# A change to a kernel

A Trainium2 kernel in raw Bass. Each change is traced through the code before it is run; then its result is given, and at the end why.

## The inputs

From the reference program:

~~~python
kernel_name = 'mk_gps_d1_gnn_r8_f9cb1d'
~~~

The reference program's inputs, by name, type and shape:

~~~text
x: float32 [1250, 1024]
src: int32 [40000]
dst: int32 [40000]
L0_gnn_W: float32 [1024, 1024]
L0_gnn_b: float32 [1024]
L0_mix_Wq: float32 [1024, 1024]
L0_mix_bq: float32 [1024]
L0_mix_Wk: float32 [1024, 1024]
L0_mix_bk: float32 [1024]
L0_mix_Wv: float32 [1024, 1024]
L0_mix_bv: float32 [1024]
L0_mix_Wo: float32 [1024, 1024]
L0_mix_bo: float32 [1024]
L0_ffn_clip_x: float32 [1]
L0_ffn_clip_down: float32 [1]
L0_ffn_w_gate: float32 [352, 1024]
L0_ffn_w_up: float32 [352, 1024]
L0_ffn_w_down: float32 [1024, 352]
~~~

## The kernel

This version passes the check below. Parts that the changes do not touch are left out, as marked.

~~~python
from contextlib import ExitStack
import concourse.bass as bass
from concourse import mybir
ALU = mybir.AluOpType
ACT = mybir.ActivationFunctionType
AX = mybir.AxisListType
F32 = mybir.dt.float32
F16 = mybir.dt.float16
BF16 = mybir.dt.bfloat16
I32 = mybir.dt.int32
U32 = mybir.dt.uint32
U16 = mybir.dt.uint16
P = 128
HALF = 512
N, D = 1250, 1024
T = -(-N // P)
LAST = N - (T - 1) * P
NP = T * P
K = D // P
HEADS, DH = 16, 64
PAIRS = HEADS // 2
E = 40000
EC = 125
C = E // EC
W = 16
WC = W * T
WINDOWS = -(-N // W)
G = 3
GROUPS = -(-C // G)
KV_GROUPS, Q_GROUPS = 4, (20, 16)
GROUPS += (2 * T - 2) * KV_GROUPS + sum(Q_GROUPS) - GROUPS
CP = GROUPS * G
FF = 352
FB = -(-FF // P)
FR = [min(P, FF - P * b) for b in range(FB)]
QMAX = 127.0
MAGIC = 1.5 * 2.0 ** 23
EPS = 1e-5
EB = [(0, P), (P, P), (2 * P, C - 2 * P)]
NCH = [(0, 512), (512, 512), (1024, 256)]
QCH = [(0, 4), (4, 3), (7, 3)]
X_UP = W_UP = 2.0 ** 8
M_UP, H_UP = 2.0 ** 8, 2.0 ** 4
COUNT_MAX = 2048
ROUNDS = -(-(E + 1) // COUNT_MAX)
assert E == EC * C and CP >= C and T == 10
def gps_layer(nc, x, src, dst, gnn_W, gnn_b, Wq, bq, Wk, bk, Wv, bv, Wo, bo,
              clip_x, clip_down, w_gate, w_up, w_down, out):
    with ExitStack() as ctx:
        def sb(name, shape, dt):
            return ctx.enter_context(nc.sbuf_tensor(name, shape, dt))
        def sems(*names):
            return {n: ctx.enter_context(nc.semaphore(n)) for n in names}
        bank = [ctx.enter_context(nc.psum_tensor(f"bank{i}", [P, HALF], F32)) for i in range(8)]
        proj, kv_acc, tp, agg = bank[0:2], bank[2:4], bank[4:6], bank[6:8]
        SLOT = K * HALF
        mem = sb("mem", [P, 8 * SLOT + 11 * D], F32)
        def part(at, *dims, dt=F32):
            size = 1
            for d in dims:
# ... lines 61 to 71 left out
        w16 = [part(slot_at[i % 4], K, 2, HALF, dt=F16) for i in range(8)]
        XIN = 4 * SLOT
        x_in = [part(XIN + i * D, D) for i in range(2)]
        RAW = XIN + 2 * D
        w_raw = [part(0 if i == 1 else RAW, K, HALF) for i in range(8)]
        QT = RAW + SLOT
# ... lines 78 to 83 left out
        XT = QT + T * D
        xT = part(XT, 2 * K, NP, dt=F16)
# ... lines 86 to 97 left out
        at = 2 * D
# ... lines 99 to 118 left out
        counts = sb("counts", [P, NP * T], U16)
# ... lines 120 to 127 left out
        ident = sb("ident", [P, P], F32)
        stats = sb("stats", [P, 2, 6], F32)
        cols = sb("cols", [P, 160], F32)
        col_at = [0]
        def col(n=1):
            col_at[0] += n
            return cols[:, col_at[0] - n:col_at[0]]
# ... lines 135 to 144 left out
        S = sems("consts", "pool_step", "edges_in", "bias_in", "x_in0", "x_in1", "dve_step",
# ... lines 146 to 149 left out
        SE = sems("e_hot", "e_mm")
        SM = sems("wo_in0", "wo_in1", "gb_in", "bo_in", "kvs", "sources", "deg_full", "deg_ready", "dinv", "prod_full",
                  "m_hi", "m_lo", "max_col", "max_T")
        SB = sems("xb_in0", "xb_in1", "x_bias", "a_ready", "mix_full", "agg_full", "mix_moved", "agg_moved",
                  "x2_step", "b_var", "b_rstd", "b_norm", "b_max", "a_more", "a_more_used")
        SF = sems("raw_in0", "raw_in1", "wq_ready", "wT_full", "wT_moved", "diag", "drow_full", "drow")
        SC = sems("clip_in", "c_step", "m_ready", "m_T", "s_row", "s_bc", "exp", "xn", "q1", "q_ready", "qT_full",
                  "qT_moved", "gate_full", "silu", "up_moved", "h_rounded", "hq", "y_full", "y_moved", "y_ready", "stored")
        def over_tiles(eng, tile):
            tile(0, 0, 0)
            tile(1, 1, 0)
            with eng.Fori(1, T // 2 - 1) as t2:
                for par in range(2):
                    tile(2 * t2 + par, par, t2)
            tile(T - 2, 0, T // 2 - 1)
            tile(T - 1, 1, T // 2 - 1)
        def kv_tiles(eng, tile):
            for t in (2, 3):
                tile(0, t, t % 2, t // 2)
            with eng.Fori(2, T // 2 - 1) as t2:
                for par in range(2):
                    tile(0, 2 * t2 + par, par, t2)
            for t in (T - 2, T - 1):
                tile(0, t, t % 2, t // 2)
            for t in (0, 1):
                tile(1, t, t, 0)
            with eng.Fori(1, T // 2) as t2:
                for par in range(2):
                    tile(1, 2 * t2 + par, par, t2)
        def kv_group(s):
            return (s - 2) * KV_GROUPS
        def q_groups(c, q, j):
            n = Q_GROUPS[c] // 8
            extra = Q_GROUPS[c] % 8 // 4
            first = (2 * T - 2) * KV_GROUPS + sum(Q_GROUPS[:c]) + q * (Q_GROUPS[c] // 2)
            at = j * n + j // 2 * extra
            return [(first + at + i, (at + i) % 2) for i in range(n + extra * (j % 2))]
        pieces = [("gu", m, b) for m in range(2) for b in range(FB)] + [("down", k, 0) for k in range(0, K, 2)]
        slots = [(t, i) for t, n in ((0, 2), (1, 0), (T - 2, 0)) for i in range(n, 4)]
        fills_of = [2 if kind == "gu" else FB for kind, _, _ in pieces]
        TILES_OF = [range(c0 // P, (c0 + w) // P) for c0, w in NCH]
        FFN_ORDER = [("quantise", 0), ("quantise", 1), ("products", 0), ("quantise", 2), ("products", 1), ("products", 2)]
        def weights_beside(h, t):
            return {(0, 2): 2, (0, 3): 3, (1, 0): 4, (1, 1): 5}.get((h, t)) if isinstance(t, int) else None
        block = ctx.enter_context(nc.Block())
        @block.sync
        def _(sp):
            halves = [(w, h) for h, ws in ((0, (Wk, Wv)), (1, (Wk, Wv)), (0, (Wq,)), (1, (Wq,)), (0, (gnn_W,)), (1, (gnn_W,)))
                      for w in ws]
            def load_w(i):
                w, h = halves[i]
                for c in range(2):
                    if i >= 2:
                        sp.wait_ge(S["w_lo"], c + 1 if i == 2 else 2 * i - 1 + c)
                    sp.dma_start(w_raw[i][:, 4 * c:4 * c + 4, :],
                                 w.rearrange("(k p) n -> p k n", p=P)[:, 4 * c:4 * c + 4, h * HALF:(h + 1) * HALF]
                                 ).then_inc(S[f"w_in{i}_{c}"], 16)
            def load_x(t, rows=P):
                if t >= 2:
                    sp.wait_ge(S["xT_full"], 2 * t - 2)
                sp.dma_start(x_in[t % 2][0:rows, :], x[t * P:t * P + rows, :]).then_inc(S[f"x_in{t % 2}"], 16)
# ... lines 211 to 235 left out
            def load_wo(n):
                sp.dma_start(wo[n], Wo.rearrange("(k p) n -> p k n", p=P)[:, :, n * HALF:(n + 1) * HALF]).then_inc(SM[f"wo_in{n}"], 16)
# ... lines 238 to 248 left out
            def load_piece(i):
                kind, a, b = pieces[i]
                if i < 2:
                    sp.wait_ge(SM["prod_full"], 2 * PAIRS)
                else:
                    sp.wait_ge(SF["wT_full"], sum(fills_of[:i - 1]))
                if kind == "gu":
                    sp.dma_start(raw[i % 2][0:FR[b], :], (w_gate, w_up)[a][b * P:b * P + FR[b], :]).then_inc(SF[f"raw_in{i % 2}"], 16)
                else:
                    sp.dma_start(raw[i % 2][:, 0:2 * FF].rearrange("p (k i) -> p k i", i=FF),
                                 w_down[a * P:(a + 2) * P, :].rearrange("(k p) i -> p k i", p=P)).then_inc(SF[f"raw_in{i % 2}"], 16)
            LOADS = {0: range(2, 4), 1: range(4, 8), T - 2: range(8, 10)}
            load_piece(0)
            load_piece(1)
            def tile(t, par, t2):
                fixed = isinstance(t, int)
                if fixed and t in LOADS:
                    for i in LOADS[t]:
                        load_piece(i)
                if not (fixed and t >= T - 2):
                    sp.wait_ge(SB["b_max"], t + 1)
                    rows = LAST if fixed and t == T - 3 else P
                    sp.dma_start(x_t[par][0:rows, :], x[bass.ds(P * t + 2 * P, rows), :]).then_inc(SB[f"xb_in{par}"], 16)
            tile(0, 0, 0)
            tile(1, 1, 0)
# ... lines 274 to 280 left out
            def store_out(t, rows):
                sp.wait_ge(SC["y_ready"], 2 * t + 2)
                sp.dma_start(out[bass.ds(P * t, rows), :],
                             x2[0:rows, bass.ds(t, 1), :].rearrange("p a d -> p (a d)")).then_inc(SC["stored"], 16)
            with sp.Fori(0, T - 1) as t:
                store_out(t, P)
# ... lines 287 to 289 left out
        def _(pool):
            pool.memset(ident[:, :], 0.0).then_inc(S["pool_step"], 1)
            pool.memset(counts[:, :].bitcast(U32), 0).then_inc(S["counts_set"], 1)
            pool.wait_ge(S["pool_step"], 1)
            pool.affine_select(out=ident[:, :], in_=ident[:, :], compare_op=ALU.not_equal, fill=1.0, base=0,
                               pattern=[[-1, P]], channel_multiplier=1).then_inc(S["consts"], 1)
            pool.iota(iota_w[:, :, :], [[0, G], [1, WC]], base=0, channel_multiplier=0,
                      allow_small_or_imprecise_dtypes=True).then_inc(S["consts"], 1)
            pool.iota(iota_p[:, :], [[1, P]], base=0, channel_multiplier=0,
                      allow_small_or_imprecise_dtypes=True).then_inc(S["consts"], 1)
            def inverse_deviation(n):
                pool.wait_ge(S["var_ready"], n + 1)
                pool.tensor_tensor(rstd, var_eps, exponent, ALU.pow).then_inc(S["rstd_ready"], 1)
            for n in range(4):
                inverse_deviation(n)
            def one_hot_src(g, i):
                pool.tensor_copy(src_col[0:EC, i, :], loT[0:EC, bass.ds(g * G, G)])
                pool.drain()
                for c in range(G):
                    pool.tensor_scalar(hot_src[0:EC, i, c, :], iota_p[0:EC, :], src_col[0:EC, i, c:c + 1], None,
                                       ALU.is_equal).then_inc(S["hot_src_ready"], 1)
            def after_group(g, i):
                pool.wait_ge(S["adj_mm"], g + 1)
                pool.wait_ge(S["consts"], 3)
                one_hot_src(g + 2, i)
            pool.wait_ge(S["columns"], 2)
            pool.wait_ge(S["consts"], 3)
            one_hot_src(0, 0)
            one_hot_src(1, 1)
            def tile(h, t, par, t2):
                for i in range(KV_GROUPS):
                    after_group(kv_group(T * h + t) + i, i % 2)
                    if i == 1 and h == 0 and not (isinstance(t, int) and t >= T - 2):
                        inverse_deviation(t + 2)
            kv_tiles(pool, tile)
            for c in range(2):
                with pool.Fori(0, 2) as q:
                    for j in range(4):
                        for g, i in q_groups(c, q, j):
                            after_group(g, i)
            pool.wait_ge(SM["deg_ready"], 1)
            pool.tensor_tensor(dinv, dinv, half_neg, ALU.pow).then_inc(SM["dinv"], 1)
# ... lines 332 to 335 left out
            def tile_b(t, par, t2):
                pool.wait_ge(SB[f"xb_in{par}"], 16 * t2 + 16)
                pool.tensor_tensor(x_t[par], x_t[par], bo_b, ALU.add).then_inc(SB["x_bias"], 1)
                pool.wait_ge(SB["b_var"], t + 1)
                pool.tensor_tensor(rstd, var_eps, exponent, ALU.pow).then_inc(SB["b_rstd"], 1)
            over_tiles(pool, tile_b)
        @block.tensor
        def _(pe):
            def transposes(t, par):
                pe.wait_ge(S["ln_done"], t + 1)
                for j in range(2):
                    if not (isinstance(t, int) and t == 0):
                        pe.wait_ge(S["xT_lo"], 2 * t + j - 1)
                        pe.wait_ge(S["xT_hi"], 2 * t + j - 1)
                    for k in range(4):
                        last = pe.transpose(tp[j][:, k * P:(k + 1) * P],
                                            x_in[par][:, (4 * j + k) * P:(4 * j + k + 1) * P], ident[:, :])
                    last.then_inc(S["xT_full"], 1)
            def count_group(g, i):
                pe.wait_ge(S["hot_src_ready"], G * (g + 1))
                pe.wait_ge(S["hot_dst_ready"], g + 1)
                if not (isinstance(g, int) and g < 2):
                    pe.wait_ge(S["adj_added"], G * (g - 1))
                for c in range(G):
                    last = pe.matmul(agg[i][:, c * WC:(c + 1) * WC], hot_src[0:EC, i, c, :], hot_dst[0:EC, i, c, :],
                                     start=(c == 0), stop=True, skip_group_check=True)
                last.then_inc(S["adj_mm"], 1)
            def node_unit(i, t, o, signal, groups=(), wait_weights=False):
                for k in range(K):
                    if wait_weights and k % 4 == 0:
                        pe.wait_ge(S["w_lo"], 2 * i + k // 4 + 1)
                    for a, b in ((0, 0), (0, 1), (1, 0)):
                        last = pe.matmul(o[:, :], xT[:, a * K + k, bass.ds(t * P, P)], w16[i][:, k, b, :],
                                         start=(k == 0 and a == b), stop=(k == K - 1 and a == 1))
                    if k == K - 1:
                        last.then_inc(signal, 1)
                    if k % 4 == 3 and groups:
                        count_group(*groups[k // 4])
            def kv_product(h, t, par):
                s = T * h + t
                fixed = isinstance(t, int)
                rows = LAST if fixed and t == T - 1 else P
                pe.wait_ge(S["k_relu"], s + 1)
                pe.wait_ge(S["kv_evac"], 4 if fixed and s < 2 else 2 * s + 2)
                for p in range(4):
                    last = pe.matmul(kv_acc[h][:, p * P:(p + 1) * P], v_t[par][0:rows, p * P:(p + 1) * P],
                                     k_t[par][0:rows, p * P:(p + 1) * P], start=(fixed and t == 0 and p == 0),
                                     stop=(fixed and t == T - 1), skip_group_check=True)
                last.then_inc(S["kv_done"], 1)
            pe.wait_ge(S["consts"], 1)
            transposes(0, 0)
            pe.wait_ge(S["xT_lo"], 2)
            node_unit(0, 0, proj[0], S["kv_full"], wait_weights=True)
            transposes(1, 1)
            pe.wait_ge(S["xT_lo"], 4)
            node_unit(0, 1, proj[1], S["kv_full"])
            pe.wait_ge(S["edges_ready"], 1)
            for b, (c0, n) in enumerate(EB):
                pe.transpose(agg[0][0:EC, c0:c0 + n], e_dst[0:n, b, :], ident[0:n, 0:n])
                pe.transpose(agg[1][0:EC, c0:c0 + n], e_src[0:n, b, :], ident[0:n, 0:n])
                pe.transpose(tp[0][0:1, c0:c0 + n], e_min[0:n, b:b + 1], ident[0:n, 0:n])
                pe.transpose(tp[1][0:1, c0:c0 + n], e_span[0:n, b:b + 1], ident[0:n, 0:n])
            pe.wait_ge(S["bias_in"], 48)
            pe.transpose(tp[0][:, C:C + K], bq_rows, ident[0:K, 0:K]).then_inc(S["edges_T"], 1)
            pe.wait_ge(S["kv_evac"], 1)
            node_unit(1, 0, proj[0], S["kv_full"], wait_weights=True)
            pe.wait_ge(S["columns"], 5)
            transposes(2, 0)
            pe.wait_ge(S["kv_evac"], 2)
            node_unit(1, 1, proj[1], S["kv_full"])
            kv_product(0, 0, 0)
            def tile(h, t, par, t2):
                s = T * h + t
                fixed = isinstance(t, int)
                groups = [(kv_group(s) + i, i % 2) for i in range(KV_GROUPS)]
                if h == 0:
                    pe.wait_ge(S["xT_lo"], 2 * t + 2)
                pe.wait_ge(S["kv_evac"], 2 * s - 1)
                node_unit(2 * h, t, proj[0], S["kv_full"], groups[0:2], wait_weights=(fixed and t == 0))
                if fixed and t == 0:
                    kv_product(0, T - 1, 1)
                else:
                    kv_product(h, t - 1, 1 - par)
                if h == 0 and not (fixed and t == T - 1):
                    transposes(t + 1, 1 - par)
                pe.wait_ge(S["kv_evac"], 2 * s)
                node_unit(2 * h + 1, t, proj[1], S["kv_full"], groups[2:4], wait_weights=(fixed and t == 0))
            kv_tiles(pe, tile)
            kv_product(1, T - 1, 1)
            def q_blocks(c, q):
                t0, n = QCH[c]
                for j in range(4):
                    pe.wait_ge(S["q_lo"], K * c + 4 * q + j + 1)
                    groups = q_groups(c, q, j) if c < 2 else []
                    for k in range(K):
                        for a, b in ((0, 0), (1, 0), (0, 1)):
                            w_q = w16_q[:, bass.ds(2 * K * q + 2 * k + b, 1), j * P:(j + 1) * P]
                            last = pe.matmul(proj[j % 2][:, 0:n * P], w_q.rearrange("p a n -> p (a n)"),
                                             xT[:, a * K + k, t0 * P:(t0 + n) * P],
                                             start=(k == 0 and a == b), stop=(k == K - 1 and b == 1))
                        if k == K - 1:
                            last.then_inc(S["q_full"], 1)
                        if k in (2, 5, 7):
                            for g, i in groups[k // 3:k // 3 + 1]:
                                count_group(g, i)
            pe.wait_ge(S["kv_evac"], 4 * T)
            pe.wait_ge(S["w_lo"], 12)
            for c in range(2):
                with pe.Fori(0, 2) as q:
# ... lines 445 to 448 left out
            with pe.If(span >= W):
                with pe.Fori(1, WINDOWS) as k:
                    with pe.Fori(0, C) as c:
                        pe.wait_ge(SE["e_hot"], 2 * ((k - 1) * C + c) + 2)
                        pe.matmul(agg[0][:, 0:WC], hot_src[0:EC, 0, 0, :], hot_dst[0:EC, 0, 0, :], start=True,
                                  stop=True).then_inc(SE["e_mm"], 1)
            q_blocks(2, 1)
            def g_tile(h, t, par):
                if not (isinstance(t, int) and h == 0):
                    pe.wait_ge(S["h_lo"], T * h + t - 1)
                node_unit(6 + h, t, proj[par], S["g_full"])
            pe.wait_ge(S["w_lo"], 16)
            pe.wait_ge(S["q_lo"], 3 * K + 2)
            g_tile(0, 0, 0)
            pe.wait_ge(SM["sources"], 1)
            for n in range(T):
                last = pe.matmul(agg[0][:, n:n + 1], sources[:, n * P:(n + 1) * P], ones, start=True, stop=True,
                                 skip_group_check=True)
            last.then_inc(SM["deg_full"], 1)
            pe.wait_ge(SM["max_col"], 1)
            pe.transpose(agg[1][0:1, 0:P], m_col, ident[:, :]).then_inc(SM["max_T"], 1)
            g_tile(0, 1, 1)
            for h in range(2):
# ... lines 472 to 475 left out
            for n in range(2):
                pe.wait_ge(SM[f"wo_in{n}"], 16)
                for p in range(PAIRS):
# ... lines 479 to 483 left out
                    pe.matmul(proj[i % 2][:, :], kvs[:, p, :], wo[n][:, p, :], start=True,
                              stop=True).then_inc(SM["prod_full"], 1)
            fill = [0]
            def piece(i):
                kind, a, b = pieces[i]
                pe.wait_ge(SF["wq_ready"], i + 1)
                for j in range(fills_of[i]):
# ... lines 491 to 493 left out
                    else:
                        pe.wait_ge(S["xT_lo"], 2 * T)
                    o = tp[f % 2]
                    if kind == "gu":
# ... lines 498 to 501 left out
                    else:
                        n = FR[j]
                        for k in range(2):
                            last = pe.transpose(o[0:n, k * P:(k + 1) * P], raw[i % 2][:, k * FF + j * P:k * FF + j * P + n],
                                                ident[:, :])
                    last.then_inc(SF["wT_full"], 1)
                    fill[0] += 1
                if kind == "down":
                    for k in range(2):
                        kk = a + k
                        pe.wait_ge(SF["diag"], kk + 1)
                        pe.matmul(kv_acc[kk // 4][:, (kk % 4) * P:(kk % 4 + 1) * P], ones_m, diag[:, kk % 2, :],
                                  start=(kk % 4 == 0), stop=True, skip_group_check=True).then_inc(SF["drow_full"], 1)
            agg_matmuls = [(s, b) for s in range(T) for b in range(2)]
            def tile_b(t, par, t2):
                fixed = isinstance(t, int)
                def beside(product):
                    if fixed and (t, product) in slots:
                        piece(slots.index((t, product)))
                def aggregate(n, fresh):
                    for s, b in agg_matmuls:
                        last = pe.matmul(agg[n][:, :], a_t[par][:, s, :], h16[:, s, b * D + n * HALF:b * D + (n + 1) * HALF],
                                         start=(fresh and s == 0 and b == 0), stop=(s == T - 1 and b == 1),
                                         skip_group_check=True)
                    return last
                pe.wait_ge(SB["a_ready"], t + 1)
                for n in range(2):
                    if not (fixed and t == 0):
                        pe.wait_ge(SB["agg_moved"], 2 * t - 1 + n)
                    aggregate(n, True).then_inc(SB["agg_full"], 1)
                with pe.If(most > COUNT_MAX):
                    with pe.Fori(0, ROUNDS - 1) as r:
                        pe.wait_ge(SB["a_more"], t * (ROUNDS - 1) + r + 1)
                        aggregate(0, False)
                        aggregate(1, False).then_inc(SB["a_more_used"], 1)
                beside(0)
                beside(1)
                for n in range(2):
# ... lines 540 to 543 left out
                    for k in range(K):
                        for a, b in ((0, 0), (0, 1), (1, 0)):
                            q_k = qT[:, bass.ds(t, 1), a * K + k, :].rearrange("p a n -> p (a n)")
                            last = pe.matmul(proj[n][:, :], q_k, m16[b][:, k, n * HALF:(n + 1) * HALF],
                                             start=(k == 0 and a == b), stop=(k == K - 1 and a == 1))
                    last.then_inc(SB["mix_full"], 1)
                    beside(2 + n)
            pe.wait_ge(SM["max_col"], 2)
            most = pe.value_load(flags[0:1, 1:2], min_val=0, max_val=E + 1)
            over_tiles(pe, tile_b)
            def broadcast(i, b):
                pe.wait_ge(SC["m_ready"], i + 1)
                pe.transpose(bank[b][0:1, 0:P], m_col, ident[:, :]).then_inc(SC["m_T"], 1)
                pe.wait_ge(SC["s_row"], i + 1)
                pe.matmul(bank[b + 1][:, 0:1], ones_r[:, :], row[:, 6:7], start=True, stop=True).then_inc(SC["s_bc"], 1)
            broadcast(0, 2)
            def xq_tile(t, par, first=False):
                pe.wait_ge(SC["q_ready"], t + 1)
                for j in range(2):
                    if not first:
                        pe.wait_ge(SC["qT_moved"], 2 * t + j - 1)
                    for k in range(4):
                        last = pe.transpose(tp[j][:, k * P:(k + 1) * P], q_c[par][:, (4 * j + k) * P:(4 * j + k + 1) * P],
                                            ident[:, :])
                    last.then_inc(SC["qT_full"], 1)
            def gate_up(c):
                c0, w = NCH[c]
                for b in range(FB):
# ... lines 572 to 576 left out
                    for m in range(2):
                        for k in range(K):
                            last = pe.matmul(pair[m][0:n, 0:w], wguT[:, 2 * k + m, b * P:b * P + n],
                                             xqT[:, k, c0:c0 + w], start=(k == 0), stop=(k == K - 1))
                        last.then_inc(SC["gate_full"], 1)
            for what, c in FFN_ORDER:
                if what == "quantise":
# ... lines 584 to 589 left out
            pe.wait_ge(SC["hq"], FB)
            def y_tile(t, par, first=False):
                for n in range(2):
                    if not first:
                        pe.wait_ge(SC["y_moved"], 2 * t + n - 3)
                    for b in range(FB):
                        r = FR[b]
                        last = pe.matmul(bank[2 * par + n + (4 if par else 0)][:, :], hq[0:r, b, bass.ds(t * P, P)],
                                         wdT[0:r, b, n * HALF:(n + 1) * HALF], start=(b == 0), stop=(b == FB - 1))
                    last.then_inc(SC["y_full"], 1)
            y_tile(0, 0, True)
            y_tile(1, 1, True)
# ... lines 602 to 605 left out
        def _(act):
            def xT_high(t):
                for j in range(2):
                    act.wait_ge(S["xT_full"], 2 * t + j + 1)
                    act.wait_ge(S["consts"], 1)
                    act.activation(xT[:, 4 * j:4 * j + 4, bass.ds(t * P, P)], tp[j][:, :].rearrange("p (k n) -> p k n", n=P),
                                   ACT.Copy, scale=X_UP).then_inc(S["xT_hi"], 1)
            def weight_high(i, c):
                act.wait_ge(S[f"w_in{i}_{c}"], 16)
                if i == 2:
                    act.wait_ge(S["w_lo"], 4)
                elif i >= 4:
                    act.wait_ge(S["kv_full"], 4 * T if i >= 6 else 2 * T)
                act.activation(w16[i][:, 4 * c:4 * c + 4, 0, :], w_raw[i][:, 4 * c:4 * c + 4, :], ACT.Copy,
                               scale=W_UP).then_inc(S["w_hi"], 1)
            def relu_k(s, par):
                act.wait_ge(S["kv_evac"], s + 1 if isinstance(s, int) and s < 2 else 2 * s + 1)
                act.activation(k_t[par], k_t[par], ACT.Relu).then_inc(S["k_relu"], 1)
            xT_high(0)
            weight_high(0, 0)
            weight_high(0, 1)
            relu_k(0, 0)
            xT_high(1)
            weight_high(1, 0)
            relu_k(1, 1)
            weight_high(1, 1)
            xT_high(2)
            def tile(h, t, par, t2):
                fixed = isinstance(t, int)
                i = weights_beside(h, t)
                relu_k(T * h + t, par)
                if i:
                    weight_high(i, 0)
                if h == 0 and not (fixed and t == T - 1):
                    xT_high(t + 1)
                if i:
                    weight_high(i, 1)
            kv_tiles(act, tile)
            for c, (t0, n) in enumerate(QCH):
                for m in range(K):
                    o = proj[m % 2][:, 0:n * P]
                    act.wait_ge(S["q_full"], K * c + m + 1)
                    act.activation(o, o, ACT.Relu, bias=bq_c[:, m:m + 1], scale=1.0 / (X_UP * W_UP)).then_inc(S["q_relu"], 1)
                    act.wait_ge(S["q_relu"], K * c + m + 1)
                    act.activation(qT[:, t0:t0 + n, m, :], o.rearrange("p (t n) -> p t n", n=P),
                                   ACT.Copy).then_inc(S["q_hi"], 1)
# ... lines 652 to 654 left out
            for h in range(2):
                with act.Fori(0, T // 2) as t2:
                    for par in range(2):
# ... lines 658 to 660 left out
                        act.activation(h16[:, bass.ds(t, 1), h * HALF:(h + 1) * HALF].rearrange("p a n -> p (a n)"),
                                       proj[par][:, :], ACT.Copy, scale=dinv_up[:, bass.ds(t, 1)]).then_inc(S["h_hi"], 1)
            for i in range(2 * PAIRS):
                n, p = i // PAIRS, i % PAIRS
                act.wait_ge(SM["prod_full"], i + 1)
                act.activation(m16[0][:, p, n * HALF:(n + 1) * HALF], proj[i % 2][:, :], ACT.Copy).then_inc(SM["m_hi"], 1)
            f = 0
            act.wait_ge(SC["c_step"], 1)
# ... lines 669 to 683 left out
            def xq_tile(t):
                for j in range(2):
                    act.wait_ge(SC["qT_full"], 2 * t + j + 1)
                    act.activation(xqT[:, 4 * j:4 * j + 4, bass.ds(t * P, P)],
                                   tp[j][:, :].rearrange("p (k n) -> p k n", n=P), ACT.Identity,
                                   bias=neg_magic).then_inc(SC["qT_moved"], 1)
# ... lines 690 to 707 left out
        def _(dve):
            steps = [0]
            def step(ins):
                steps[0] += 1
                ins.then_inc(S["dve_step"], 1)
                dve.wait_ge(S["dve_step"], steps[0])
            def layernorm(n, par, n2):
                x_n = x_in[par]
                dve.wait_ge(S[f"x_in{par}"], 16 * n2 + 16)
                for h in range(2):
                    dve.bn_stats(stats[:, h, :], x_n[:, h * HALF:(h + 1) * HALF]).then_inc(S["ln_step"], 1)
                dve.drain()
                dve.bn_aggr(mv, stats[:, :, :].rearrange("p a b -> p (a b)")).then_inc(S["ln_step"], 1)
                dve.wait_ge(S["ln_step"], 3 * n + 3)
                dve.tensor_scalar(var_eps, mv[:, 1:2], EPS, None, ALU.add).then_inc(S["var_ready"], 1)
                dve.wait_ge(S["rstd_ready"], n + 1)
                dve.tensor_scalar(x_n, x_n, mv[:, 0:1], rstd, ALU.subtract, ALU.mult).then_inc(S["ln_done"], 1)
            def xT_low(t):
                for j in range(2):
                    dve.wait_ge(S["xT_hi"], 2 * t + j + 1)
                    high, low = [xT[:, a * K + 4 * j:a * K + 4 * j + 4, bass.ds(t * P, P)] for a in range(2)]
                    dve.scalar_tensor_tensor(low, tp[j][:, :].rearrange("p (k n) -> p k n", n=P), X_UP, high, ALU.mult,
                                             ALU.subtract).then_inc(S["xT_lo"], 1)
            def weight_low(i, c):
                dve.wait_ge(S["w_hi"], 2 * i + 1 + c)
                s = slice(4 * c, 4 * c + 4)
                dve.scalar_tensor_tensor(w16[i][:, s, 1, :], w_raw[i][:, s, :], W_UP, w16[i][:, s, 0, :], ALU.mult,
                                         ALU.subtract).then_inc(S["w_lo"], 1)
            def kv_evac(h, t, j, par):
                s = T * h + t
                o, b = ((k_t, bk_b), (v_t, bv_b))[j]
                if isinstance(t, int) and s < 2:
                    dve.wait_ge(S["kv_full"], 2 * j + s + 1)
                    dve.wait_ge(S["bias_in"], 48)
                    acc = proj[s]
                else:
                    if j == 0:
                        dve.wait_ge(S["kv_done"], s - 1)
                    dve.wait_ge(S["kv_full"], 2 * s + j + 1)
                    acc = proj[j]
                dve.scalar_tensor_tensor(o[par], acc[:, :], 1.0 / (X_UP * W_UP), b[:, h * HALF:(h + 1) * HALF],
                                         ALU.mult, ALU.add).then_inc(S["kv_evac"], 1)
            for e in (e_dst, e_src):
                dve.memset(e[EB[2][1]:P, 2, :], 0.0).then_inc(S["scratch_set"], 1)
# ... lines 752 to 755 left out
            step(dve.memset(keyT[:, C:], -1.0))
            step(dve.memset(loT[:, C:], 0.0))
            step(dve.memset(base_row[:, C:], 0))
            dve.nop().then_inc(SC["c_step"], 1)
            dve.nop().then_inc(S["q_lo"], 2)
            dve.nop().then_inc(SB["a_more_used"], 1)
            layernorm(0, 0, 0)
            xT_low(0)
            weight_low(0, 0)
            weight_low(0, 1)
            layernorm(1, 1, 0)
            dve.wait_ge(S["edges_in"], 64)
            dst_i, src_i, tile_i = e_dst.bitcast(I32), e_src.bitcast(I32), e_tmp.bitcast(I32)
            lowest = e_min[:, 0:3].rearrange("p (b a) -> p b a", a=1).broadcast_to([P, 3, EC])
            step(dve.tensor_reduce(e_min[:, 0:3], dst_i, AX.X, ALU.min))
            step(dve.tensor_reduce(e_span[:, 0:3], dst_i, AX.X, ALU.max))
            step(dve.tensor_tensor(e_span[:, 0:3], e_span[:, 0:3], e_min[:, 0:3], ALU.subtract))
            step(dve.tensor_tensor(e_dst, dst_i, lowest, ALU.subtract))
            step(dve.tensor_scalar(tile_i, src_i, 7, None, ALU.logical_shift_right))
            step(dve.scalar_tensor_tensor(e_dst, e_dst, float(T), tile_i, ALU.mult, ALU.add))
            step(dve.tensor_scalar(tile_i, src_i, P - 1, None, ALU.bitwise_and))
            step(dve.tensor_copy(e_src, tile_i))
            dve.nop().then_inc(S["edges_ready"], 1)
            kv_evac(0, 0, 0, 0)
            xT_low(1)
            weight_low(1, 0)
            kv_evac(0, 1, 0, 1)
            weight_low(1, 1)
            dve.wait_ge(S["edges_T"], 1)
            dve.tensor_scalar(base_row[:, 0:C], tp[0][0:1, 0:C], float(T), None, ALU.mult).then_inc(S["columns"], 1)
            dve.tensor_copy(loT[0:EC, 0:C], agg[1][0:EC, 0:C]).then_inc(S["columns"], 1)
            dve.tensor_copy(keyT[0:EC, 0:C], agg[0][0:EC, 0:C]).then_inc(S["columns"], 1)
            dve.tensor_copy(bq_c[:, :], tp[0][:, C:C + K]).then_inc(S["columns"], 1)
            dve.tensor_reduce(flags[:, 0:1], tp[1][0:1, 0:C], AX.X, ALU.max).then_inc(S["columns"], 1)
            layernorm(2, 0, 1)
            kv_evac(0, 0, 1, 0)
            xT_low(2)
            dve.wait_ge(S["counts_set"], 1)
            dve.wait_ge(S["consts"], 3)
            by_node = counts[:, :].rearrange("p (n s) -> p n s", s=T)
            for t in range(T):
                r = P if t < T - 1 else LAST
                step(dve.tensor_copy(by_node[:, t * P:t * P + r, t], ident[:, 0:r]))
            dve.wait_ge(S["columns"], 5)
            def one_hot_dst(g, i):
                key = keyT[0:EC, bass.ds(g * G, G)].rearrange("p (g a) -> p g a", a=1).broadcast_to([EC, G, WC])
                dve.tensor_tensor(hot_dst[0:EC, i], iota_w[0:EC], key, ALU.is_equal).then_inc(S["hot_dst_ready"], 1)
            def count(g, i):
                dve.wait_ge(S["adj_mm"], g + 1)
                for k in range(G):
                    c = g * G + k
                    at = dve.value_load(base_row[0:1, bass.ds(c, 1)], min_val=0, max_val=(N - 1) * T)
                    if not (isinstance(c, int) and c == 0):
                        dve.wait_ge(S["adj_added"], c)
                    window = counts[:, bass.ds(at, WC)]
                    dve.tensor_tensor(window, agg[i][:, k * WC:(k + 1) * WC], window,
                                      ALU.add).then_inc(S["adj_added"], 1)
                one_hot_dst(g + 2, i)
            one_hot_dst(0, 0)
            one_hot_dst(1, 1)
            layernorm(3, 1, 1)
            kv_evac(0, 1, 1, 1)
            def tile(h, t, par, t2):
                fixed = isinstance(t, int)
                first = kv_group(T * h + t)
                i = weights_beside(h, t)
                count(first, 0)
                count(first + 1, 1)
                kv_evac(h, t, 0, par)
                if i:
                    weight_low(i, 0)
                if h == 0 and not (fixed and t >= T - 2):
                    layernorm(t + 2, par, t2 + 1)
                if h == 0 and not (fixed and t == T - 1):
                    xT_low(t + 1)
                count(first + 2, 0)
                count(first + 3, 1)
                kv_evac(h, t, 1, par)
                if i:
                    weight_low(i, 1)
            kv_tiles(dve, tile)
            def q_low(c, m, acc):
                t0, n = QCH[c]
                dve.wait_ge(S["q_hi"], K * c + m + 1)
                high, low = [qT[:, t0:t0 + n, bass.ds(m + a * K, 1), :] for a in range(2)]
                dve.tensor_tensor(low, acc[:, 0:n * P].rearrange("p (t a n) -> p t a n", a=1, n=P), high,
                                  ALU.subtract).then_inc(S["q_lo"], 1)
            for c in range(2):
# ... lines 844 to 879 left out
            NS = NP // 4
# ... lines 881 to 893 left out
            def counts_tile(t):
                return counts[:, bass.ds(t * P * T, P * T)].rearrange("p (n s) -> p s n", s=T)
            def a_tile(t, par):
                dve.tensor_scalar(a_t[par], counts_tile(t), float(COUNT_MAX), None, ALU.min).then_inc(SB["a_ready"], 1)
# ... lines 898 to 906 left out
            for i in range(2 * PAIRS):
                n, p = i // PAIRS, i % PAIRS
                dve.wait_ge(SM["m_hi"], i + 1)
                s = slice(n * HALF, (n + 1) * HALF)
                dve.tensor_tensor(m16[1][:, p, s], proj[i % 2][:, :], m16[0][:, p, s], ALU.subtract).then_inc(SM["m_lo"], 1)
                if i == 1:
                    a_tile(0, 0)
# ... lines 914 to 918 left out
            def weight_scale(i, w, n):
                step(dve.tensor_reduce(wsc[0:n, i:i + 1], w, AX.X, ALU.max, apply_absolute_value=True))
                step(dve.tensor_scalar(wsc[0:n, i:i + 1], wsc[0:n, i:i + 1], 1.0 / QMAX, None, ALU.mult))
                step(dve.reciprocal(wrc[0:n, i:i + 1], wsc[0:n, i:i + 1]))
                step(dve.tensor_scalar(w, w, wrc[0:n, i:i + 1], MAGIC, ALU.mult, ALU.add))
                step(dve.tensor_scalar(w, w, MAGIC + QMAX, MAGIC - QMAX - 1.0, ALU.min, ALU.max))
# ... lines 925 to 938 left out
            def tile_b(t, par, t2):
# ... lines 940 to 942 left out
                def beside(product):
                    if fixed and (t, product) in slots:
                        piece(slots.index((t, product)))
# ... lines 946 to 986 left out
                dve.tensor_reduce(mx[0:r, bass.ds(t, 1)], x_t[par][0:r, :], AX.X, ALU.max,
                                  apply_absolute_value=True).then_inc(SB["b_max"], 1)
            over_tiles(dve, tile_b)
            dve.wait_ge(SF["drow_full"], K)
            for j in range(2):
                step(dve.tensor_copy(d_row[:, j * HALF:(j + 1) * HALF], kv_acc[j][:, :]))
            def scale(i, columns, dst, rdst):
                step(dve.tensor_reduce(m_col, columns, AX.X, ALU.max))
                dve.nop().then_inc(SC["m_ready"], 1)
# ... lines 996 to 1009 left out
            def xq_tile(t):
                if t >= 2:
                    dve.wait_ge(SC["qT_full"], 2 * t - 2)
                q = q_c[t % 2]
                step(dve.tensor_scalar(q, x2[:, t, :], ln_mean[:, t:t + 1], ln_rstd[:, t:t + 1], ALU.subtract, ALU.mult))
                step(dve.tensor_scalar(q, q, rs_x, MAGIC, ALU.mult, ALU.add))
                dve.tensor_scalar(q, q, MAGIC + QMAX, MAGIC - QMAX - 1.0, ALU.min, ALU.max).then_inc(SC["q_ready"], 1)
# ... lines 1017 to 1048 left out
_INS = ['x', 'src', 'dst', 'L0_gnn_W', 'L0_gnn_b', 'L0_mix_Wq', 'L0_mix_bq', 'L0_mix_Wk', 'L0_mix_bk', 'L0_mix_Wv',
        'L0_mix_bv', 'L0_mix_Wo', 'L0_mix_bo', 'L0_ffn_clip_x', 'L0_ffn_clip_down', 'L0_ffn_w_gate', 'L0_ffn_w_up',
        'L0_ffn_w_down']
def kernel(**inputs):
# ... lines 1053 to 1057 left out
    for name in _INS:
        a = np.ascontiguousarray(inputs[name])
        arrays[f"in_{name}"] = a
        args.append(nc.dram_tensor(f"in_{name}", a.shape, mybir.dt.from_np(a.dtype), kind="ExternalInput").ap())
    out = nc.dram_tensor("out_x", (N, D), F32, kind="ExternalOutput").ap()
# ... lines 1063 to 1066 left out
~~~

## The check

Each version is built for the chip and then run in the instruction-level simulator with its race detector on. The run must end, and the outputs must be finite and agree with the reference within bounds. A version can fail by a data race, a semaphore race, a deadlock, NaN or inf, wrong values, a read of memory that it has not written, or a refusal by the build. The simulator fills memory that was never written with NaN and refuses most reads of bytes that still belong to an earlier tile. The race detector takes semaphore waits and drains, with what follows from them, as order. Queue order serves between TensorE's matmuls and transposes, except in the row-tile case below; on another engine it does not order a compute instruction's write after an earlier compute instruction's read, whatever the distance. It also counts as data races, when nothing orders them, two engines on one PSUM bank and 32-partition quadrant, reads included; two matmuls from different row tiles of one tiling mode into one bank and quadrant; and two Pool instructions in which different Q7 cores both read or both write the same 16 partitions, the cores being counted from each operand's start partition. A wait on an engine's compute instruction covers its earlier compute instructions. Most reads of SBUF or PSUM bytes last written under another tensor's name are refused, padding included.

## Change 1, to the kernel above

~~~diff
--- before.py
+++ after.py
@@ -27,8 +27,8 @@
 WINDOWS = -(-N // W)
 G = 3
 GROUPS = -(-C // G)
-KV_GROUPS, Q_GROUPS = 4, (20, 16)
-GROUPS += (2 * T - 2) * KV_GROUPS + sum(Q_GROUPS) - GROUPS
+KV_GROUPS, LATE_GROUPS, Q_GROUPS = 4, 6, (12, 8)
+GROUPS += T * KV_GROUPS + (T - 2) * LATE_GROUPS + sum(Q_GROUPS) - GROUPS
 CP = GROUPS * G
 FF = 352
 FB = -(-FF // P)
@@ -176,12 +176,15 @@
             with eng.Fori(1, T // 2) as t2:
                 for par in range(2):
                     tile(1, 2 * t2 + par, par, t2)
-        def kv_group(s):
-            return (s - 2) * KV_GROUPS
+        def kv_groups(h, t):
+            n, first = KV_GROUPS, (T * h + t - 2) * KV_GROUPS
+            if h == 1 and not isinstance(t, int):
+                n, first = LATE_GROUPS, T * KV_GROUPS + (t - 2) * LATE_GROUPS
+            return [(first + i, i % 2) for i in range(n)]
         def q_groups(c, q, j):
             n = Q_GROUPS[c] // 8
             extra = Q_GROUPS[c] % 8 // 4
-            first = (2 * T - 2) * KV_GROUPS + sum(Q_GROUPS[:c]) + q * (Q_GROUPS[c] // 2)
+            first = T * KV_GROUPS + (T - 2) * LATE_GROUPS + sum(Q_GROUPS[:c]) + q * (Q_GROUPS[c] // 2)
             at = j * n + j // 2 * extra
             return [(first + at + i, (at + i) % 2) for i in range(n + extra * (j % 2))]
         pieces = [("gu", m, b) for m in range(2) for b in range(FB)] + [("down", k, 0) for k in range(0, K, 2)]
@@ -317,8 +320,8 @@
             one_hot_src(0, 0)
             one_hot_src(1, 1)
             def tile(h, t, par, t2):
-                for i in range(KV_GROUPS):
-                    after_group(kv_group(T * h + t) + i, i % 2)
+                for g, i in kv_groups(h, t):
+                    after_group(g, i)
                     if i == 1 and h == 0 and not (isinstance(t, int) and t >= T - 2):
                         inverse_deviation(t + 2)
             kv_tiles(pool, tile)
@@ -360,17 +363,22 @@
                     last = pe.matmul(agg[i][:, c * WC:(c + 1) * WC], hot_src[0:EC, i, c, :], hot_dst[0:EC, i, c, :],
                                      start=(c == 0), stop=True, skip_group_check=True)
                 last.then_inc(S["adj_mm"], 1)
-            def node_unit(i, t, o, signal, groups=(), wait_weights=False):
-                for k in range(K):
-                    if wait_weights and k % 4 == 0:
-                        pe.wait_ge(S["w_lo"], 2 * i + k // 4 + 1)
-                    for a, b in ((0, 0), (0, 1), (1, 0)):
-                        last = pe.matmul(o[:, :], xT[:, a * K + k, bass.ds(t * P, P)], w16[i][:, k, b, :],
-                                         start=(k == 0 and a == b), stop=(k == K - 1 and a == 1))
-                    if k == K - 1:
+            def node_unit(i, t, o, signal, groups=(), fresh_x=False, fresh_w=False):
+                parts = [(k, a, b) for k in range(K) for a, b in ((0, 0), (0, 1), (1, 0))]
+                if fresh_x or fresh_w:
+                    parts = [(k, a, b) for a, b in ((0, 0), (1, 0), (0, 1)) for k in range(K)]
+                for at, (k, a, b) in enumerate(parts):
+                    if fresh_x and (a, k) in ((0, 0), (0, 4), (1, 0), (1, 4)) and b == 0:
+                        pe.wait_ge(S[("xT_hi", "xT_lo")[a]], 2 * t + k // 4 + 1)
+                    if fresh_w and k in (0, 4) and a == 0:
+                        pe.wait_ge(S[("w_hi", "w_lo")[b]], 2 * i + k // 4 + 1)
+                    last = pe.matmul(o[:, :], xT[:, a * K + k, bass.ds(t * P, P)], w16[i][:, k, b, :],
+                                     start=(at == 0), stop=(at == len(parts) - 1))
+                    if at == len(parts) - 1:
                         last.then_inc(signal, 1)
-                    if k % 4 == 3 and groups:
-                        count_group(*groups[k // 4])
+                    for n in range(len(groups)):
+                        if at + 1 == len(parts) * (n + 1) // len(groups):
+                            count_group(*groups[n])
             def kv_product(h, t, par):
                 s = T * h + t
                 fixed = isinstance(t, int)
@@ -384,12 +392,17 @@
                 last.then_inc(S["kv_done"], 1)
             pe.wait_ge(S["consts"], 1)
             transposes(0, 0)
-            pe.wait_ge(S["xT_lo"], 2)
-            node_unit(0, 0, proj[0], S["kv_full"], wait_weights=True)
+            node_unit(0, 0, proj[0], S["kv_full"], fresh_x=True, fresh_w=True)
             transposes(1, 1)
-            pe.wait_ge(S["xT_lo"], 4)
-            node_unit(0, 1, proj[1], S["kv_full"])
+            node_unit(0, 1, proj[1], S["kv_full"], fresh_x=True)
+            pe.wait_ge(S["kv_evac"], 1)
+            node_unit(1, 0, proj[0], S["kv_full"], fresh_w=True)
+            transposes(2, 0)
+            pe.wait_ge(S["kv_evac"], 2)
+            node_unit(1, 1, proj[1], S["kv_full"])
             pe.wait_ge(S["edges_ready"], 1)
+            pe.wait_ge(S["xT_hi"], 6)
+            pe.wait_ge(S["xT_lo"], 6)
             for b, (c0, n) in enumerate(EB):
                 pe.transpose(agg[0][0:EC, c0:c0 + n], e_dst[0:n, b, :], ident[0:n, 0:n])
                 pe.transpose(agg[1][0:EC, c0:c0 + n], e_src[0:n, b, :], ident[0:n, 0:n])
@@ -397,29 +410,24 @@
                 pe.transpose(tp[1][0:1, c0:c0 + n], e_span[0:n, b:b + 1], ident[0:n, 0:n])
             pe.wait_ge(S["bias_in"], 48)
             pe.transpose(tp[0][:, C:C + K], bq_rows, ident[0:K, 0:K]).then_inc(S["edges_T"], 1)
-            pe.wait_ge(S["kv_evac"], 1)
-            node_unit(1, 0, proj[0], S["kv_full"], wait_weights=True)
-            pe.wait_ge(S["columns"], 5)
-            transposes(2, 0)
-            pe.wait_ge(S["kv_evac"], 2)
-            node_unit(1, 1, proj[1], S["kv_full"])
             kv_product(0, 0, 0)
             def tile(h, t, par, t2):
                 s = T * h + t
                 fixed = isinstance(t, int)
-                groups = [(kv_group(s) + i, i % 2) for i in range(KV_GROUPS)]
-                if h == 0:
-                    pe.wait_ge(S["xT_lo"], 2 * t + 2)
+                groups = kv_groups(h, t)
+                half = len(groups) // 2
                 pe.wait_ge(S["kv_evac"], 2 * s - 1)
-                node_unit(2 * h, t, proj[0], S["kv_full"], groups[0:2], wait_weights=(fixed and t == 0))
+                node_unit(2 * h, t, proj[0], S["kv_full"], groups[:half], fresh_x=(h == 0), fresh_w=(h == 1 and fixed and t == 0))
                 if fixed and t == 0:
                     kv_product(0, T - 1, 1)
                 else:
                     kv_product(h, t - 1, 1 - par)
                 if h == 0 and not (fixed and t == T - 1):
+                    if fixed and t == 2:
+                        pe.wait_ge(S["columns"], 5)
                     transposes(t + 1, 1 - par)
                 pe.wait_ge(S["kv_evac"], 2 * s)
-                node_unit(2 * h + 1, t, proj[1], S["kv_full"], groups[2:4], wait_weights=(fixed and t == 0))
+                node_unit(2 * h + 1, t, proj[1], S["kv_full"], groups[half:], fresh_w=(h == 1 and fixed and t == 0))
             kv_tiles(pe, tile)
             kv_product(1, T - 1, 1)
             def q_blocks(c, q):
@@ -621,24 +629,23 @@
             def relu_k(s, par):
                 act.wait_ge(S["kv_evac"], s + 1 if isinstance(s, int) and s < 2 else 2 * s + 1)
                 act.activation(k_t[par], k_t[par], ACT.Relu).then_inc(S["k_relu"], 1)
+            weight_high(0, 0)
             xT_high(0)
-            weight_high(0, 0)
             weight_high(0, 1)
+            weight_high(1, 0)
+            xT_high(1)
+            weight_high(1, 1)
             relu_k(0, 0)
-            xT_high(1)
-            weight_high(1, 0)
             relu_k(1, 1)
-            weight_high(1, 1)
             xT_high(2)
             def tile(h, t, par, t2):
                 fixed = isinstance(t, int)
                 i = weights_beside(h, t)
                 relu_k(T * h + t, par)
-                if i:
-                    weight_high(i, 0)
                 if h == 0 and not (fixed and t == T - 1):
                     xT_high(t + 1)
                 if i:
+                    weight_high(i, 0)
                     weight_high(i, 1)
             kv_tiles(act, tile)
             for c, (t0, n) in enumerate(QCH):
@@ -762,8 +769,14 @@
             layernorm(0, 0, 0)
             xT_low(0)
             weight_low(0, 0)
+            layernorm(1, 1, 0)
             weight_low(0, 1)
-            layernorm(1, 1, 0)
+            xT_low(1)
+            kv_evac(0, 0, 0, 0)
+            weight_low(1, 0)
+            weight_low(1, 1)
+            layernorm(2, 0, 1)
+            kv_evac(0, 1, 0, 1)
             dve.wait_ge(S["edges_in"], 64)
             dst_i, src_i, tile_i = e_dst.bitcast(I32), e_src.bitcast(I32), e_tmp.bitcast(I32)
             lowest = e_min[:, 0:3].rearrange("p (b a) -> p b a", a=1).broadcast_to([P, 3, EC])
@@ -776,26 +789,22 @@
             step(dve.tensor_scalar(tile_i, src_i, P - 1, None, ALU.bitwise_and))
             step(dve.tensor_copy(e_src, tile_i))
             dve.nop().then_inc(S["edges_ready"], 1)
-            kv_evac(0, 0, 0, 0)
-            xT_low(1)
-            weight_low(1, 0)
-            kv_evac(0, 1, 0, 1)
-            weight_low(1, 1)
+            kv_evac(0, 0, 1, 0)
+            xT_low(2)
+            layernorm(3, 1, 1)
+            dve.wait_ge(S["counts_set"], 1)
+            dve.wait_ge(S["consts"], 3)
+            by_node = counts[:, :].rearrange("p (n s) -> p n s", s=T)
+            for t in range(T):
+                r = P if t < T - 1 else LAST
+                step(dve.tensor_copy(by_node[:, t * P:t * P + r, t], ident[:, 0:r]))
+            kv_evac(0, 1, 1, 1)
             dve.wait_ge(S["edges_T"], 1)
             dve.tensor_scalar(base_row[:, 0:C], tp[0][0:1, 0:C], float(T), None, ALU.mult).then_inc(S["columns"], 1)
             dve.tensor_copy(loT[0:EC, 0:C], agg[1][0:EC, 0:C]).then_inc(S["columns"], 1)
             dve.tensor_copy(keyT[0:EC, 0:C], agg[0][0:EC, 0:C]).then_inc(S["columns"], 1)
             dve.tensor_copy(bq_c[:, :], tp[0][:, C:C + K]).then_inc(S["columns"], 1)
             dve.tensor_reduce(flags[:, 0:1], tp[1][0:1, 0:C], AX.X, ALU.max).then_inc(S["columns"], 1)
-            layernorm(2, 0, 1)
-            kv_evac(0, 0, 1, 0)
-            xT_low(2)
-            dve.wait_ge(S["counts_set"], 1)
-            dve.wait_ge(S["consts"], 3)
-            by_node = counts[:, :].rearrange("p (n s) -> p n s", s=T)
-            for t in range(T):
-                r = P if t < T - 1 else LAST
-                step(dve.tensor_copy(by_node[:, t * P:t * P + r, t], ident[:, 0:r]))
             dve.wait_ge(S["columns"], 5)
             def one_hot_dst(g, i):
                 key = keyT[0:EC, bass.ds(g * G, G)].rearrange("p (g a) -> p g a", a=1).broadcast_to([EC, G, WC])
@@ -813,24 +822,25 @@
                 one_hot_dst(g + 2, i)
             one_hot_dst(0, 0)
             one_hot_dst(1, 1)
-            layernorm(3, 1, 1)
-            kv_evac(0, 1, 1, 1)
             def tile(h, t, par, t2):
                 fixed = isinstance(t, int)
-                first = kv_group(T * h + t)
+                groups = kv_groups(h, t)
+                half = len(groups) // 2
                 i = weights_beside(h, t)
-                count(first, 0)
-                count(first + 1, 1)
+                for g in groups[:half - 1]:
+                    count(*g)
                 kv_evac(h, t, 0, par)
+                count(*groups[half - 1])
+                if h == 0 and not (fixed and t == T - 1):
+                    xT_low(t + 1)
                 if i:
                     weight_low(i, 0)
                 if h == 0 and not (fixed and t >= T - 2):
                     layernorm(t + 2, par, t2 + 1)
-                if h == 0 and not (fixed and t == T - 1):
-                    xT_low(t + 1)
-                count(first + 2, 0)
-                count(first + 3, 1)
+                for g in groups[half:-1]:
+                    count(*g)
                 kv_evac(h, t, 1, par)
+                count(*groups[-1])
                 if i:
                     weight_low(i, 1)
             kv_tiles(dve, tile)
~~~

### Trace

1. The diff, in order.
- Constants: `LATE_GROUPS = 6`, `Q_GROUPS = (12, 8)`, new `GROUPS` sum.
- `kv_group(s)` becomes `kv_groups(h, t)`, a list of pairs (group, slot); `q_groups` gets a new base.
- Pool `tile`: iterates over the pairs; touches `hot_src`, `var_eps`, `rstd`, `rstd_ready`.
- PE `node_unit`: new matmul order, waits on `xT_hi`, `xT_lo`, `w_hi`, `w_lo`, groups spread over the 24 matmuls.
- PE prologue and `tile`: unit order, edge transposes later (`tp`, `agg`), `columns` wait moved.
- ACT: order of `weight_high`, `xT_high`, `relu_k`.
- DVE prologue and `tile`: order of `layernorm`, `xT_low`, `weight_low`, `kv_evac`, counts.

2. Group numbering. C = 320, so 107 groups; the new sum is 40 + 48 + 20 = 108, and CP stays 324. For h = 0, t = 2 gives 0..3 and t = 9 gives 28..31. For h = 1, t = 0 gives 32..35, t = 1 gives 36..39. Register t = 2 gives 40..45; t = 9 gives 82..87. `q_groups` starts at 40 + 48 = 88. For c = 0: n = 1, extra = 1, counts 1, 2, 1, 2 per j, six per q, reaching 99. For c = 1: four per q, 100..107. Every base is even, so slots alternate. The numbering is contiguous and agrees with CP.

3. `node_unit` waits. With `fresh_x` and `fresh_w` the order is (0,0), (1,0), (0,1), each over eight k. At a = 0, b = 0, k = 0 the waits are `xT_hi >= 2t+1` and `w_hi >= 2i+1`; at k = 4 each is one higher. At a = 1 the `xT_lo` waits follow, and at b = 1 the `w_lo` waits. `start=(at == 0)` and `stop` at 23 bracket one accumulation group. Three late groups fall after matmuls 8, 16 and 24; `kv_full` is incremented before the last. Each operand's producer is covered by its own wait.

4. Prologue progress: does a cycle arise? DVE `xT_low(1)` needs `transposes(1, 1)`, behind unit (0,0), which needs `w_lo` 2; `weight_low(0, 1)` precedes it. `layernorm(2)` needs `load_x(2)`, which waits `xT_full >= 2`, met by the first transposes. `kv_evac(0, 1, 0, 1)` needs `kv_full` 2, from `node_unit(0, 1, ...)`. `kv_evac(0, 0, 1, 0)` needs `kv_full` 3, whose unit waits `kv_evac` 1. `kv_evac(0, 1, 1, 1)` needs 4, whose unit waits 2. The edge transposes wait `edges_ready`, `xT_hi` 6, `xT_lo` 6; DVE waits `edges_T` after all of those. The chain runs forward. Pool's first four `inverse_deviation` calls finish with DVE's `layernorm(3)`, before `columns`, so Pool is not stuck either.

5. Banks. Edge transposes overwrite `tp` only after `xT_hi` and `xT_lo` reach 6, so both readers of `transposes(2, 0)` are done. `transposes(3, 1)` at t = 2 waits `columns` 5, so the DVE reads of `tp[0]` and `tp[1]` are done. `agg` reads are covered by `hot_dst_ready`, issued after DVE waits `columns` 5. No conflict appears.

6. Tile t = 2 on DVE: `count(0)`, `kv_evac`, `count(1)`, `xT_low(3)`, `layernorm(4)`, `count(2)`, `kv_evac`, `count(3)`. `kv_evac` j = 0 needs `kv_full` 5, whose unit contains group 0 but increments before group 1. Group 1 has no `adj_added` wait; group 2 needs `adj_added` 3, from `count(0)`. Late tiles count two groups before `kv_evac`, and group index 2 needs only index 0 added. These tiles advance.

7. Pool `tile`. The old loop had `for i in range(KV_GROUPS)`, so `i == 1` held once per tile. The new loop is `for g, i in kv_groups(h, t)`, where i is `i % 2`: values 0, 1, 0, 1. The test `if i == 1 and h == 0 and not (...)` is untouched and now holds twice. At t = 2, `inverse_deviation(4)` runs after group 1 and again after group 3. Does a wait make the second call harmless?

8. Entering, `rstd_ready` is 4. The first call waits `var_ready >= 5`, writes `rstd`, makes `rstd_ready` 5. DVE `layernorm(4)` waits `rstd_ready >= 5` and then reads `rstd` in `tensor_scalar(x_n, x_n, mv[:, 0:1], rstd, ...)`. The second call waits `var_ready >= 5`, already met by the write of `var_eps` before that read, and writes `rstd` again, with `rstd_ready` 6. It does not wait `ln_done`.

9. Could `after_group(3, 1)` order it? That waits `adj_mm >= 4`. PE's group 3 needs `hot_dst_ready >= 4`, given by `count(1)`, which stands before `layernorm(4)` on DVE, and `adj_added >= 6`, also from `count(1)`. Its unit waits `kv_evac >= 4`, from the prologue; `transposes(3, 1)` waits `ln_done >= 4`, which is `layernorm(3)`, and `xT_lo` up to 6. `after_group(2, 0)` needs only earlier events. Nothing reaches Pool from the DVE read in `layernorm(4)`. The Trainium skill's architecture page says engines synchronise only through semaphores, so the Pool write and the DVE read of `rstd` are unordered.

10. The surplus also lets the next tile through. `layernorm(5)` waits `rstd_ready >= 6`, which the second call of t = 2 already meets, so it may use the rstd of tile 4. The wait cannot hold DVE for Pool's tile-5 pow, so that write of `rstd` races with the read as well. The DVE write of `var_eps` in `layernorm(5)` is also unordered with the second call's read: the `hot_src` of groups 4 and 5, which DVE's counts depend on, come before that call in Pool's program. Values would drift too, but only as a consequence. The increments all come from one engine in order, so the count itself is not a semaphore race.

11. ACT order: `weight_high(2, 0)` still waits `w_lo` 4, and `xT_high(3)` before it needs only `ln_done` 4, already given. No cycle there. The DVE q section is partly left out, and the verdict does not rest on it.

12. Weighing: no deadlock shows ahead of tile 2. The doubled `inverse_deviation` leaves Pool's `rstd` write unordered with DVE's `rstd` read on every schedule, from t = 2 on; wrong normalisation is second to it. The forecast is a data race on `rstd` (with `var_eps` beside it).

Verdict before the run: it fails with a data race (chance of passing: 3 in 100).

### Result

The version failed with a data race.

~~~text
RaceCondition: Single-core race (core 0)
WRITE(cols) without proper synchronization with prior op READ(cols) which is DVE instruction #87, but this WRITE is only synchronized with DVE instructions through #86.
Prior Instruction I-7235 : DVE TensorScalarPtr wait:S[rstd_ready]>=5 out=[dt.float32@mem_set+16384:[[44032, 128], [1, 1024]]] in=[dt.float32@mem_set+16384:[[44032, 128], [1, 1024]], dt.float32@cols_set:[[160, 128], [1, 1]], dt.float32@cols_set+4:[[160, 128], [1, 1]]] op0=AluOpType.subtract reverse0=False op1=AluOpType.mult reverse1=False apply_transpose=False is_tensor_scalar_addr=False is_scalar_tensor_tensor=False is_tensor_tensor_scan=False negate_second_output=False  update:S[ln_done]++1
Current Instruction I-271 :  PL TensorTensor wait:S[var_ready]>=5 out=[dt.float32@cols_set+4:[[160, 128], [1, 1]]] in=[dt.float32@cols_set+2:[[160, 128], [1, 1]], dt.float32@cols_set+3:[[160, 128], [1, 1]]] op=AluOpType.pow  update:S[rstd_ready]++1
~~~

## Trying a fix

Steps 7 to 9 found this: Pool I-271, waiting `var_ready` >= 5, is the second `inverse_deviation(4)` overwriting `rstd` (`cols_set+4`), while DVE I-7235, waiting `rstd_ready` >= 5, reads it. A repair must call it once per tile, selected by position rather than slot.

~~~diff
--- before.py
+++ after.py
@@ -321,7 +321,7 @@
             one_hot_src(1, 1)
             def tile(h, t, par, t2):
-                for g, i in kv_groups(h, t):
+                for at, (g, i) in enumerate(kv_groups(h, t)):
                     after_group(g, i)
-                    if i == 1 and h == 0 and not (isinstance(t, int) and t >= T - 2):
+                    if at == 1 and h == 0 and not (isinstance(t, int) and t >= T - 2):
                         inverse_deviation(t + 2)
             kv_tiles(pool, tile)
~~~

Position 1 occurs once per tile, so `rstd_ready` again matches `var_ready`, and each new `rstd` follows the previous layernorm's read. The patch adds no wait. The remaining risk is a second fault behind the early stop: the left-out DVE query section, or scratch memory shared with the `kv_evac` calls moved before the edge steps. The printed order shows no cycle, so a pass is likely. Chance of passing: 85 in 100.

The patched version passed the check.

The run passed, which confirms that `inverse_deviation` once per tile removes the reported fault and that no second fault stood behind it in the simulator; the patched version was not run on a chip. The patch cures the fault: `enumerate` with `at == 1` adds no wait, and the six-group late tiles, the matmul order and the new prologue all stay. No overlap is given up. Selecting by position is one way to do it, not the only one: what the repair needs is one call for each layernorm.

## Why change 1 failed

The deciding rule is in the check: semaphore waits and drains, with what follows from them, give the order between Pool and DVE. Before the change `i` ran over 0..3, so each tile with `h == 0` and t below `T - 2` made one call, and the `var_ready` increment which that call waited for stands after the previous layernorm's read of `rstd` in DVE's program. The second call waits for a count that was reached before the read of its own layernorm, so nothing orders it after that read.

A chip would likely be harmed (not run). Repeating the pow on an unchanged `var_eps` gives the same value, but the extra increment meets `layernorm(5)`'s `rstd_ready >= 6` early, so stale `rstd` can normalise that tile.

The trace in hindsight. The forecast was right, and by the real cause. Steps 7 and 8 decided it; step 9 closed the possible orderings through `adj_mm >= 4`, `adj_added >= 6` and `kv_evac >= 4`, all of which recount correctly.

Step 11 is false in "needs only `ln_done` 4": `xT_high(3)` waits `consts` 1 and `xT_full` 7 and 8, and `transposes(3, 1)` behind them also needs `columns` 5, `xT_hi` and `xT_lo` up to 6, and stands after `kv_evac` waits on PE. Those events still come earlier, so no cycle follows. Step 6 leaves `weight_low(2, 0)`, between `xT_low(3)` and `layernorm(4)`, and the closing `weight_low(2, 1)` out of its list for t = 2; they wait `w_hi` 5 and 6 from ACT, which closes no cycle either.

The first result settles the `rstd` pair. The `var_eps` race and stale value of step 10 are not named by its message; the patched version has neither, since each `rstd_ready` count again stands for one layernorm. No deciding step used left-out lines.

To carry over. When a loop variable changes meaning, here from group index to `i % 2` slot, recount every untouched test on it, and compare the increments it guards with what the waiting engine expects per trip.
